# A change to a kernel

A Trainium2 kernel in Tile. Each change is traced through the code before it is run; then its result is given, and at the end why.

## The reference

~~~python
import numpy as np
import jax
import jax.numpy as jnp
def _softmax(x, axis=-1):
    return jax.nn.softmax(x, axis=axis)
def _gelu(x):
    return jax.nn.gelu(x, approximate=True)
def _silu(x):
    return jax.nn.silu(x)
def _sigmoid(x):
    return jax.nn.sigmoid(x)
def _layernorm(x, axis=-1, eps=1e-05):
    m = jnp.mean(x, axis=axis, keepdims=True)
    v = jnp.var(x, axis=axis, keepdims=True)
    return (x - m) / jnp.sqrt(v + eps)
def _scatter_add(tgt, idx, src, axis=0):
    return tgt.at[idx].add(src)
def _segment_sum(src, seg, n):
    return jax.ops.segment_sum(src, seg, n)
kernel_name = 'mk_gnn_preln_d2_gnn_r8_7d0ddf'
def setup_inputs(seed: int=0):
    np.random.seed(seed)
    _w = jnp.asarray
    def _rec_inputs():
        import jax
        import jax.numpy as jnp
        _gk = jax.random.key(seed)
        x = -0.0003019 + 1 * jax.random.normal(jax.random.fold_in(_gk, 1), (1250, 1024), jnp.float32)
        _s = jax.random.randint(jax.random.fold_in(_gk, 2), (20000,), 0, 1250, jnp.int32)
        _d = jax.random.randint(jax.random.fold_in(_gk, 3), (20000,), 0, 1250, jnp.int32)
        _loop = jnp.arange(1250, dtype=jnp.int32)
        src = jnp.concatenate([_s, _d, _loop])
        dst = jnp.concatenate([_d, _s, _loop])
        _o = jnp.argsort(dst, stable=True)
        src = src[_o]
        dst = dst[_o]
        edge_type_2 = jax.random.randint(jax.random.fold_in(_gk, 13), (41250,), 0, 2, jnp.int32)
        return (x, src, dst, edge_type_2)
    x, src, dst, edge_type_2 = _rec_inputs()
    def _L0_gnn_setup():
        import jax, jax.numpy as jnp
        import numpy as np
        D_MODEL = 1024
        D_FF = 286
        NUM_REL = 2
        EPS = 1e-06
        def t5_layer_norm(x, weight):
            var = jnp.mean(jnp.square(x.astype(jnp.float32)), axis=-1, keepdims=True)
            return weight * (x * jax.lax.rsqrt(var + EPS))
        def rgcn_conv(x, edge_index, edge_type, W_rel, W_root, bias):
            N = x.shape[0]
            src, dst = (edge_index[0], edge_index[1])
            h_src = x[src]
            out = x @ W_root + bias
            for r in range(NUM_REL):
                w = (edge_type == r).astype(x.dtype)
                msg = h_src @ W_rel[r] * w[:, None]
                sums = jax.ops.segment_sum(msg, dst, num_segments=N)
                cnt = jax.ops.segment_sum(w, dst, num_segments=N)
                out = out + sums / jnp.maximum(cnt, 1.0)[:, None]
            return out
        key = jax.random.key(seed)
        ks = jax.random.split(key, 8)
        N, E = (2500, 40000)
        hidden_states = jax.random.normal(ks[0], (N, D_MODEL), dtype=jnp.float32)
        edge_index = jax.random.randint(ks[1], (2, E), 0, N, dtype=jnp.int64)
        edge_type = jax.random.randint(ks[2], (E,), 0, NUM_REL, dtype=jnp.int64)
        ln_weight = jnp.ones((D_MODEL,), dtype=jnp.float32)
        W_rel = jax.random.normal(ks[3], (NUM_REL, D_MODEL, D_FF), dtype=jnp.float32) * (1.0 / np.sqrt(D_MODEL))
        W_root = jax.random.normal(ks[4], (D_MODEL, D_FF), dtype=jnp.float32) * (1.0 / np.sqrt(D_MODEL))
        conv_bias = jnp.zeros((D_FF,), dtype=jnp.float32)
        wo_weight = jax.random.normal(ks[5], (D_FF, D_MODEL), dtype=jnp.float32) * (1.0 / np.sqrt(D_FF))
        return {'hidden_states': hidden_states, 'edge_index': edge_index, 'edge_type': edge_type, 'ln_weight': ln_weight, 'W_rel': W_rel, 'W_root': W_root, 'conv_bias': conv_bias, 'wo_weight': wo_weight}
    _L0_gnn_all = _L0_gnn_setup()
    _L0_gnn_in = {k: v for k, v in _L0_gnn_all.items() if k in ('ln_weight', 'W_rel', 'W_root', 'conv_bias', 'wo_weight')}
    del _L0_gnn_all
    def _L1_gnn_setup():
        import jax, jax.numpy as jnp
        import numpy as np
        NEG_SLOPE = 0.1
        EPS = 1e-05
        key = jax.random.key(seed)
        k1, k2, k3, k4, k5 = jax.random.split(key, 5)
        N, E, DIN, DOUT = (1250, 20000, 1024, 1024)
        x = jax.random.normal(k1, (N, DIN), dtype=jnp.float32)
        W = jax.random.normal(k2, (DIN, DOUT), dtype=jnp.float32) * 0.02
        a = jax.random.normal(k3, (1, 2 * DOUT), dtype=jnp.float32) * 0.02
        src = jax.random.randint(k4, (E,), 0, N, dtype=jnp.int64)
        dst = jax.random.randint(k5, (E,), 0, N, dtype=jnp.int64)
        return {'x': x, 'W': W, 'a': a, 'src': src, 'dst': dst}
    _L1_gnn_all = _L1_gnn_setup()
    _L1_gnn_in = {k: v for k, v in _L1_gnn_all.items() if k in ('W', 'a')}
    del _L1_gnn_all
    return {'x': x, 'src': src, 'dst': dst, 'edge_type_2': edge_type_2, 'L0_gnn_ln_weight': _L0_gnn_in['ln_weight'], 'L0_gnn_W_rel': _L0_gnn_in['W_rel'], 'L0_gnn_W_root': _L0_gnn_in['W_root'], 'L0_gnn_conv_bias': _L0_gnn_in['conv_bias'], 'L0_gnn_wo_weight': _L0_gnn_in['wo_weight'], 'L1_gnn_W': _L1_gnn_in['W'], 'L1_gnn_a': _L1_gnn_in['a']}
def reference(x, src, dst, edge_type_2, L0_gnn_ln_weight, L0_gnn_W_rel, L0_gnn_W_root, L0_gnn_conv_bias, L0_gnn_wo_weight, L1_gnn_W, L1_gnn_a):
    import jax
    import jax.numpy as jnp
    def _L0_gnn_ref(hidden_states, edge_index, edge_type, ln_weight, W_rel, W_root, conv_bias, wo_weight):
        import jax, jax.numpy as jnp
        import numpy as np
        D_MODEL = 1024
        D_FF = 286
        NUM_REL = 2
        EPS = 1e-06
        def t5_layer_norm(x, weight):
            var = jnp.mean(jnp.square(x.astype(jnp.float32)), axis=-1, keepdims=True)
            return weight * (x * jax.lax.rsqrt(var + EPS))
        def rgcn_conv(x, edge_index, edge_type, W_rel, W_root, bias):
            N = x.shape[0]
            src, dst = (edge_index[0], edge_index[1])
            h_src = x[src]
            out = x @ W_root + bias
            for r in range(NUM_REL):
                w = (edge_type == r).astype(x.dtype)
                msg = h_src @ W_rel[r] * w[:, None]
                sums = jax.ops.segment_sum(msg, dst, num_segments=N)
                cnt = jax.ops.segment_sum(w, dst, num_segments=N)
                out = out + sums / jnp.maximum(cnt, 1.0)[:, None]
            return out
        norm_x = t5_layer_norm(hidden_states, ln_weight)
        y = jax.nn.elu(rgcn_conv(norm_x, edge_index, edge_type, W_rel, W_root, conv_bias))
        y = y @ wo_weight
        return hidden_states + y
    def _L1_gnn_ref(x, W, a, src, dst):
        import jax, jax.numpy as jnp
        import numpy as np
        NEG_SLOPE = 0.1
        EPS = 1e-05
        N = x.shape[0]
        d = W.shape[1]
        h = x @ W
        a_l, a_r = (a[0, :d], a[0, d:])
        al = h @ a_l
        ar = h @ a_r
        e = jnp.exp(-jax.nn.leaky_relu(al[src] + ar[dst], negative_slope=NEG_SLOPE))
        rowsum = jax.ops.segment_sum(e, src, num_segments=N)
        h_prime = jax.ops.segment_sum(e[:, None] * h[dst], src, num_segments=N)
        h_prime = h_prime / (rowsum[:, None] + EPS)
        return jax.nn.elu(h_prime)
    edge_index = jnp.stack([src, dst])
    h = jnp.maximum(_layernorm(x, axis=-1), 0.0)
    x = x + _L0_gnn_ref(h, edge_index, edge_type_2, L0_gnn_ln_weight, L0_gnn_W_rel, L0_gnn_W_root, L0_gnn_conv_bias, L0_gnn_wo_weight)
    h = jnp.maximum(_layernorm(x, axis=-1), 0.0)
    x = x + _L1_gnn_ref(h, L1_gnn_W, L1_gnn_a, src, dst)
    return x
_drawn_inputs = setup_inputs
def setup_inputs(seed=0):
    import zlib
    import numpy as np
    out = dict(_drawn_inputs(seed))
    spreads = {'L0_gnn_ln_weight': (1.0, 0.2), 'L0_gnn_conv_bias': (0.0, 0.1)}
    factors = {'L1_gnn_a': 8.0}
    for name, (base, spread) in spreads.items():
        noise = np.random.default_rng([zlib.crc32(name.encode()), seed]).standard_normal(out[name].shape)
        drawn = base * np.exp(spread * noise) if base else spread * noise
        out[name] = jnp.asarray(drawn.astype(out[name].dtype))
    for name, factor in factors.items():
        out[name] = (out[name] * factor).astype(out[name].dtype)
    return out
~~~

## The kernel

This version passes the check below. Parts that the changes do not touch are left out, as marked.

~~~python
from contextlib import ExitStack
import concourse.bass as bass
import concourse.tile as tile
from concourse import mybir
from concourse.masks import make_identity
from concourse._compat import with_exitstack
F32 = mybir.dt.float32
F16 = mybir.dt.float16
BF16 = mybir.dt.bfloat16
I32 = mybir.dt.int32
U16 = mybir.dt.uint16
AF = mybir.ActivationFunctionType
ALU = mybir.AluOpType
AX = mybir.AxisListType
PSUM = bass.MemoryType.PSUM
def _bcast_rows(ap, n_part, width, offset=0):
    return bass.AP(tensor=ap.tensor, offset=ap.offset + offset, ap=[[0, n_part], [1, width]])
F32R = mybir.dt.float32r
N = 1250
T = 10
ROWS = [min(128, N - t * 128) for t in range(T)]
PE_ = 125
J = 3
GE = J * PE_
NG = 110
W = 16
NPAD = 1280
def general_arm(tc, out_ctx, x, src, dst, etype, ln_w, w_rel, w_root, conv_bias, wo, w_gat, a_gat, out,
                ident, ones, eps5, eps6, const, wt, xs_full, cnt_raw):
    nc = tc.nc
    ctx = out_ctx
    N, D = x.shape
    E = src.shape[0]
    F = w_root.shape[1]
    P = 125
    T = N // P
    NCH = E // P
    QP = 110
    J = NCH // QP
    U = 8
    KD = D // 128
# ... lines 42 to 45 left out
    xs = [t_[:P] for t_ in xs_full]
    cnt = cnt_raw.bitcast(U16)[:P, :T * 2 * N].rearrange("p (t r n) -> p t r n", t=T, r=2)
    lnw = const.tile([128, KD], F32, name="lnw_g")
    bias = const.tile([P, F], F32, name="bias_g")
    wpool_ctx = ExitStack()
    wo_p = wpool_ctx.enter_context(tc.tile_pool(name="wo_p", bufs=1, side="right"))
    wcat = [w[:, :3 * F] for w in wt]
    wo_sb = wo_p.tile([128, 3, D], F32, name="wo_g")
    with ExitStack() as ec:
        ep = ec.enter_context(tc.tile_pool(name="ep", bufs=1))
# ... lines 56 to 76 left out
        meta = ep.tile([P, NCH + U, 2], F32, name="meta")
# ... lines 78 to 81 left out
        keys = ep.tile([P, T, 2, 128], F16, name="keys")
        nc.gpsimd.iota(keys, pattern=[[P, T], [N, 2], [1, 128]], base=-N, channel_multiplier=0,
                       allow_small_or_imprecise_dtypes=True)
# ... lines 85 to 92 left out
        lo = ep.tile([QP, J], F32, name="lo")
        nc.vector.tensor_reduce(lo, dstf, AX.X, ALU.min)
        nc.vector.tensor_scalar_add(lo, lo, -float(P))
        hi = ep.tile([QP, J], F32, name="hi")
# ... lines 97 to 102 left out
        ends = ep.tile([QP, 2, T, J], F32, name="ends")
# ... lines 104 to 108 left out
        with tc.tile_pool(name="eps", bufs=2, space=PSUM) as eps:
# ... lines 110 to 161 left out
    yh = ctx.enter_context(tc.tile_pool(name="yh", bufs=1))
    ps = ctx.enter_context(tc.tile_pool(name="ps", bufs=2, space=PSUM))
    sm = ctx.enter_context(tc.tile_pool(name="sm", bufs=4))
    def small(name):
        return sm.tile([P, 1], F32, name=name)
# ... lines 167 to 178 left out
        nc.scalar.activation(h, xt, AF.Relu, bias=nmr, scale=rstd)
        return h
    def transposed(work, h, scale):
        hT = work.tile([128, KD, P], F32, name="hT")
        for g in range(KD // 4):
            pt = ps.tile([128, 4, 128], F32, name="tp", bufs=4)
# ... lines 185 to 201 left out
    with tc.tile_pool(name="work1", bufs=1) as work:
# ... lines 203 to 215 left out
        def products(t, kept):
            hT, rms = kept
            py = ps.tile([P, 2, 512], F32, name="mm")
# ... lines 219 to 234 left out
    with tc.tile_pool(name="work2", bufs=1) as work:
# ... lines 236 to 243 left out
                    pt = ps.tile([128, 4, 128], F32, name="tp", bufs=4)
# ... lines 245 to 250 left out
        def means(t, both):
            pm = ps.tile([P, 2, 512], F32, name="mm")
# ... lines 253 to 258 left out
            for r in range(2):
                inv = small("inv")
# ... lines 261 to 271 left out
            pt = ps.tile([128, 4, 128], F32, name="tp", bufs=4)
# ... lines 273 to 277 left out
            po = ps.tile([P, 2, 512], F32, name="mm")
# ... lines 279 to 285 left out
    hs = {}
    n_al = const.tile([P, T], F32, name="n_al")
    n_ar = const.tile([P, T], F32, name="n_ar")
    with tc.tile_pool(name="work3", bufs=1) as work:
        a_sb = work.tile([P, 2, D], F32, name="a_sb", bufs=1)
        nc.scalar.dma_start(a_sb.rearrange("p a d -> p (a d)"), _bcast_rows(a_gat, P, 2 * D))
        def product(t, hT):
            ph = ps.tile([P, 2, 512], F32, name="mm")
# ... lines 294 to 297 left out
            hg = yh.tile([P, D], F32, name=f"h{t}", tag=f"yh{t}")
# ... lines 299 to 306 left out
    with tc.tile_pool(name="work4", bufs=1) as work:
        rows = work.tile([P, T, P], F32, name="rows", bufs=1)
        for g0 in range(0, T, 4):
            n = min(4, T - g0)
            pt = ps.tile([128, 4, 128], F32, name="tp", bufs=4)
# ... lines 312 to 315 left out
        def weights(s, _):
            cols = slice(s * P, (s + 1) * P)
            c = work.tile([P, T, P], F32, name="c")
            nc.vector.tensor_tensor(c, cnt[:, :, 0, cols], cnt[:, :, 1, cols], ALU.add)
            z = work.tile([P, T, P], F32, name="z")
            nc.vector.tensor_tensor(z, rows[:, s:s + 1, :].to_broadcast([P, T, P]),
                                    n_ar[:, :, None].to_broadcast([P, T, P]), ALU.add)
            nc.vector.scalar_tensor_tensor(z, z, 0.1, z, op0=ALU.mult, op1=ALU.min)
            nc.vector.scalar_tensor_tensor(z, c, 1e30, z, op0=ALU.mult, op1=ALU.min)
            nc.scalar.activation(z, z, AF.Exp)
            nc.vector.tensor_mul(c, c, z)
            return c
        def sums(s, c):
            pp = ps.tile([P, 2, 512], F32, name="mm")
            prs = ps.tile([128, 4, 128], F32, name="tp", bufs=4)
            for t in range(T):
                st, sp = t == 0, t == T - 1
                nc.tensor.matmul(prs[:P, 0, 0:1], c[:, t, :], ones[:P], start=st, stop=sp)
                for n in range(2):
                    nc.tensor.matmul(pp[:, n, :], c[:, t, :], hs[t][:, n * 512:(n + 1) * 512],
                                     start=st, stop=sp)
            inv = small("inv")
            nc.vector.tensor_scalar_add(inv, prs[:P, 0, 0:1], 1e-5)
            nc.vector.reciprocal(inv, inv)
            hp = work.tile([P, D], F32, name="hp")
            nc.vector.tensor_scalar(hp, pp.rearrange("p a b -> p (a b)"), inv, None, op0=ALU.mult)
            ex = work.tile([P, D], F32, name="ex")
            nc.vector.tensor_scalar_min(ex, hp, 0.0)
            nc.scalar.activation(ex, ex, AF.Exp)
            nc.vector.scalar_tensor_tensor(ex, ex, -1.0, xs[s], op0=ALU.add, op1=ALU.add)
            nc.vector.scalar_tensor_tensor(ex, hp, 0.0, ex, op0=ALU.max, op1=ALU.add)
# ... lines 347 to 353 stand in the diff
    F = w_root.shape[1]
# ... lines 355 to 360 stand in the diff
    ps = ctx.enter_context(tc.tile_pool(name="ps", bufs=2, space=PSUM))
    sm = ctx.enter_context(tc.tile_pool(name="sm", bufs=4))
    def small(name):
        return sm.tile([128, 1], F32, name=name)
    def bank(name, dtype=F32):
        return ps.tile([128, 4, 128], dtype, name=name, tag="tp", bufs=3)
    def own_bank(name):
        return ps.tile([128, 4, 128], F32, name=name, tag="own", bufs=1)
    def norm_relu(work, xt, n):
# ... lines 370 to 373 left out
        nc.vector.bn_aggr(mv[:n], st[:n])
        rstd = small("rstd")
        nc.scalar.activation(rstd[:n], mv[:n, 1:2], AF.Sqrt, bias=eps5[:n], scale=1.0)
# ... lines 377 to 383 stand in the diff
        hT = work.tile([128, KD, 128], F32, name="hT", bufs=2)
        for g in range(KD // 4):
            pt = bank("tp")
            for i in range(4):
                k = 4 * g + i
                nc.tensor.transpose(pt[:, i, :n], h[:n, k * 128:(k + 1) * 128], ident[:n, :n])
            o = hT[:, 4 * g:4 * g + 4, :n]
            if (g + turn) % 2 == 0:
                nc.scalar.activation(o, pt[:, :, :n], AF.Copy)
            else:
                nc.vector.tensor_copy(o, pt[:, :, :n])
        return hT
# ... lines 396 to 402 stand in the diff
        idle = own_bank("idle")
        for _ in range(12):
            nc.tensor.matmul(idle[:, 0, :], ident, ident, start=True, stop=True)
        loads(0)
        nc.sync.dma_start(rows, edges)
        nc.sync.dma_start(firsts_at, _bcast_rows(firsts, 128, NG))
        loads(1)
        work = c1.enter_context(tc.tile_pool(name="work1", bufs=2))
        c1.enter_context(tc.manual_schedule(
            engines={mybir.EngineType.PE, mybir.EngineType.DVE, mybir.EngineType.Activation}))
        los = {}
        def low_hots(q):
            los[q // 2] = hot.tile([PE_, 128, 2 * J], BF16, name="lo", bufs=2)
# ... lines 416 to 479 left out
                hTs[t] = work.tile([128, KD, 128], F32, name="hT", bufs=2), []
# ... lines 481 to 485 left out
        def scaled(t, g):
            n, (hT, pts) = ROWS[t], hTs[t]
            for i in range(4):
                k = 4 * g + i
                nc.scalar.activation(hT[:, k, :n], pts[g][:, i, :n], AF.Copy, scale=lnw[:, k:k + 1])
        def residual(t):
            n = ROWS[t]
            nc.gpsimd.dma_start(xs[t][:n], hs_.pop(t)[:n], accum_op=ALU.add)
        def first_part(t):
# ... lines 495 to 501 stand in the diff
                y0[:n].rearrange("p (a b) -> p a b", a=2), py[:n, :, F:F + HF], rms[:n],
                bias[:n].rearrange("p (a b) -> p a b", a=2), op0=ALU.mult, op1=ALU.add,
            )
            nc.scalar.activation(yb[:n, 0, :, :F], py[:n, :, :F], AF.Copy, scale=rms[:n])
            nc.gpsimd.memset(yb[:n, 0, :, F:F + 1], 1.0)
        def second_part(t):
            n, py, yb, rms = ROWS[t], pys.pop(t), ybs[t], rmss.pop(t)
            rest = work.tile([128, D], F32, name="rest", tag="rest", bufs=1)[:, :2 * F].rearrange("p (r f) -> p r f", r=2)
# ... lines 510 to 513 left out
        def third_part(t):
            n, rest, yb = ROWS[t], rests_.pop(t), ybs[t]
# ... lines 516 to 526 left out
        nc.vector.scalar_tensor_tensor(keys, block, float(W), d, op0=ALU.mult, op1=ALU.add)
# ... lines 528 to 589 left out
            pys[t] = ps.tile([128, 2, 512], F32, name="mm")
# ... lines 591 to 608 left out
                done = max(done, want)
        for part in (first_part, second_part, third_part):
            part(T - 1)
    wg = wt
# ... lines 613 to 625 stand in the diff
    os2 = [meta[:, 288 * i:288 * i + F] for i in range(2)]
    a_of = [turned("a").rearrange("p k n -> p (k n)") for _ in range(2)]
    def load_weights(k):
        nc.sync.dma_start(w2[k][:, :, :H], w_gat[k * 128:(k + 1) * 128, :].rearrange("p (h c) -> p h c", h=2))
# ... lines 630 to 633 left out
    for (f0, f1), w in zip(FB, wo_of):
        nc.sync.dma_start(w, wo[f0:f1, :])
    for i in range(4):
        nc.sync.dma_start(rest_w[32 * i:32 * i + FR], wo[256:F, :])
    for k in range(2, KD):
# ... lines 639 to 645 stand in the diff
        nc.vector.tensor_tensor(wo4[64:], rest_w[64:], high_w[64:], ALU.subtract)
    def score_column(k, i):
        nc.vector.scalar_tensor_tensor(spare.rearrange("p (h c) -> p h c", h=2), w2[k][:, :, :H], -1.0,
                                       a_of[i].rearrange("p (h c) -> p h c", h=2), op0=ALU.mult,
                                       op1=ALU.mult, accum_out=w2[k][:, i, H:])
    def means(t):
        n = ROWS[t]
        pm = ps.tile([128, 2, 512], F32, name="mm")
# ... lines 654 to 662 left out
        inv = sm.tile([128, 2], F32, name="inv2")
# ... lines 664 to 672 left out
    def elu(t, o):
# ... lines 674 to 679 left out
        high, low = r[:n, 0::2, :FR], r[:n, 1::2, :FR]
# ... lines 681 to 694 left out
    def way_back(t, turned_o):
        n = ROWS[t]
        oT, rT = turned_o
        po = ps.tile([128, 2, 512], F32, name="mm")
        for c in range(2):
            cs = slice(c * 512, (c + 1) * 512)
            for i in range(2):
                nc.tensor.matmul(po[:n, c, :], oT[:, i, :n], wo_of[i][:, cs], start=(i == 0), stop=False)
            nc.tensor.matmul(po[:n, c, :], rT[:, :n], wo4[:, cs], start=False, stop=True)
        return po
# ... lines 705 to 710 stand in the diff
    nc.vector.memset(score, 0.0)
    n_al, n_ar = score[:, 0, :], score[:, 1, :]
    rows = meta[:, D + 2:D + 2 + T * 128].rearrange("p (t n) -> p t n", t=T)
    def three(name):
# ... lines 715 to 728 stand in the diff
        for i, (c0, c1) in enumerate(CUTS):
            o = pp[:n, i, :c1 - c0] if i < 2 else p3[:n, :c1 - c0]
            for k in range(KD):
                nc.tensor.matmul(o, hT[:, k, :n], wg[k][:, c0:c1], start=(k == 0), stop=(k == KD - 1))
        new_h(t)
        hg = hs[t]
# ... lines 735 to 742 stand in the diff
    def weight_sums(k):
        nc.vector.tensor_tensor(t1s[k], w12[k], w11[k], ALU.subtract)
        nc.vector.tensor_tensor(t2s[k], w22[k], t1s[k], ALU.subtract)
        nc.vector.tensor_tensor(t4s[k], w21[k], t2s[k], ALU.subtract)
    def last_weight_sums():
        for k in range(KH):
# ... lines 749 to 762 left out
    def turn_second(i):
# ... lines 764 to 766 left out
        for g in range(2):
            pt = bank("tp")
            p["p2"].append(pt)
            for k in range(4):
                c = 4 * g + k
                nc.tensor.transpose(pt[:, k, :n], h[:n, c * 128:(c + 1) * 128], ident[:n, :n])
        p["s1"], p["s2"] = s12[:, 0], s12[:, 1]
        p["a2"] = turned("a2")
        nc.scalar.activation(p["a2"][:, 4:, :n], p["p2"][1][:, :, :n], AF.Copy)
        nc.vector.tensor_tensor(p["s1"][:, :, :n], p["p2"][0][:, :, :n], p["a2"][:, 4:, :n], ALU.add)
        nc.vector.tensor_tensor(p["s2"], p["s1"], p["a1"][:, :4, :], ALU.subtract)
# ... lines 778 to 784 stand in the diff
        c0, c1 = JS[j]
        for k in range(KH):
            nc.tensor.matmul(o[:a.shape[2], :c1 - c0], a[:, k, :], b[k][:, c0:c1], start=(start and k == 0),
                             stop=(k == KH - 1), skip_group_check=not start)
# ... lines 789 to 823 left out
    def p3(i, j):
# ... lines 825 to 827 left out
        nc.vector.tensor_tensor(o, o, u["z"][:, :u["m"]], ALU.add)
    def row(t):
        pt = bank("tp")
        nc.tensor.transpose(pt[:, 0, :], n_al[:, t:t + 1].to_broadcast([128, 128]), ident)
        nc.vector.tensor_copy(rows[:, t, :], pt[:, 0, :])
# ... lines 833 to 907 stand in the diff
    def turn(t):
        hTs[t] = transposed(work, hs_.pop(t), ROWS[t], 0)
    hs_ = {}
    columns = [(k, i) for k in range(KD) for i in range(2)]
    def some_columns(n):
        for _ in range(n):
            if columns:
                score_column(*columns.pop(0))
    with tc.manual_schedule(
            engines={mybir.EngineType.PE, mybir.EngineType.DVE, mybir.EngineType.Activation}):
# ... lines 918 to 934 left out
    norm(1)
    add_back(T - 2, way_back(T - 2, oTs.pop(T - 2)))
    oTs[T - 1] = turn_back(T - 1, os_.pop(T - 1))
# ... lines 938 to 943 stand in the diff
    add_back(T - 1, way_back(T - 1, oTs.pop(T - 1)))
# ... lines 945 to 956 stand in the diff
    p1(*order[0])
    for (i, j), after in zip(order, order[1:] + [None]):
        p2(i, j)
# ... lines 960 to 966 left out
        if after:
            p1(*after)
            if j == 1:
                turn_second(i + 1)
        p4(i, j)
        p3(i, j)
# ... lines 973 to 990 stand in the diff
    tc: tile.TileContext,
    x: bass.AP,
    src: bass.AP,
    dst: bass.AP,
    etype: bass.AP,
# ... lines 996 to 1007 left out
):
    nc = tc.nc
    D = x.shape[1]
    F = w_root.shape[1]
    KD = D // 128
# ... lines 1013 to 1021 stand in the diff
    def loads(part):
        if part == 0:
            for c in (slice(0, 512), slice(512, D)):
                nc.sync.dma_start(xs[0][:, c], x[:128, c])
        for k in range(1) if part == 0 else range(1, KD):
# ... lines 1027 to 1034 left out
    eps5 = const.tile([128, 1], F32, name="eps5")
    nc.vector.memset(eps5, 1e-5)
    eps6 = const.tile([128, 1], F32, name="eps6")
    nc.vector.memset(eps6, 1e-6)
    ones = const.tile([128, 1], F32, name="ones")
    lnw = const.tile([128, KD], F32, name="lnw")
    nc.scalar.dma_start(lnw, lnw_cols)
    nc.scalar.activation(ones, eps5, AF.Sqrt)
    bias = const.tile([128, F], F32, name="bias")
    ident = const.tile([128, 128], F32, name="ident")
    make_identity(nc, ident)
    n_odd = const.tile([1, 1], I32, name="n_odd")
    meta = const.tile([128, 2376], F32, name="meta")
    parts, at = [], 0
# ... lines 1049 to 1051 left out
    keys = parts[0].rearrange("p (q j) -> p q j", j=J)
    lows = parts[1].bitcast(F16).rearrange("p (q j) -> p q j", j=J)
    hot_ck = parts[2].bitcast(BF16).rearrange("p (q c) -> p q c", c=2 * T)
    iota_lo = parts[3].bitcast(F16).rearrange("p (l j) -> p l j", j=2 * J)
    nc.vector.memset(ones, 1.0)
    iota_key, iota_ck, ck = parts[4].bitcast(F16), parts[5].bitcast(F16), parts[6]
    firsts_at = meta[:, at - NG:at].bitcast(I32)
    nc.gpsimd.iota(iota_key, pattern=[[1, 2 * T * W]], base=0, channel_multiplier=0,
                   allow_small_or_imprecise_dtypes=True)
    nc.gpsimd.iota(iota_lo, pattern=[[1, 128], [0, 2 * J]], base=0, channel_multiplier=0,
                   allow_small_or_imprecise_dtypes=True)
    nc.gpsimd.iota(iota_ck, pattern=[[1, 2 * T]], base=1, channel_multiplier=0,
                   allow_small_or_imprecise_dtypes=True)
# ... lines 1065 to 1075 stand in the diff
        'L0_gnn_conv_bias', 'L0_gnn_wo_weight', 'L1_gnn_W', 'L1_gnn_a']
_OUTS = [((1250, 1024), 'float32')]
def _laid_out(inputs):
    import numpy as _np
# ... lines 1080 to 1087 left out
    }
def kernel(**inputs):
    import numpy as _np
    import concourse.bacc as _bacc
# ... lines 1092 to 1098 stand in the diff
    for name in inputs:
        a = _np.ascontiguousarray(inputs[name])
        arrays[f"in_{name}_dram"] = a
        args.append(nc.dram_tensor(f"in_{name}_dram", a.shape, _mybir.dt.from_np(a.dtype), kind="ExternalInput").ap())
    for i, (shape, dtype) in enumerate(_OUTS):
        dt = _mybir.dt.from_np(_np.dtype(dtype))
        args.append(nc.dram_tensor(f"out_{i}_dram", shape, dt, kind="ExternalOutput").ap())
# ... lines 1106 to 1110 left out
~~~

## The check

Each version is built for the chip and then run in the instruction-level simulator with its race detector on. The run must end, and the outputs must be finite and agree with the reference within bounds. A version can fail by a data race, a semaphore race, a deadlock, NaN or inf, wrong values, a read of memory that it has not written, or a refusal by the build. The simulator fills memory that was never written with NaN and refuses most reads of bytes that still belong to an earlier tile. Tile gives a tile its slot at its first write; tiles of one tag take their slots in the order in which the code first writes them, while other ready work may be reordered; a deadlock over slots is found when the kernel is built. The race detector takes semaphore waits and drains, with what follows from them, as order. Queue order serves between TensorE's matmuls and transposes, except in the row-tile case below; on another engine it does not order a compute instruction's write after an earlier compute instruction's read, whatever the distance. It also counts as data races, when nothing orders them, two engines on one PSUM bank and 32-partition quadrant, reads included; two matmuls from different row tiles of one tiling mode into one bank and quadrant; and two Pool instructions in which different Q7 cores both read or both write the same 16 partitions, the cores being counted from each operand's start partition. A wait on an engine's compute instruction covers its earlier compute instructions. Most reads of SBUF or PSUM bytes last written under another tensor's name are refused, padding included.

## Change 1, to the kernel above

~~~diff
--- before.py
+++ after.py
@@ -347,7 +347,7 @@
             nc.sync.dma_start(out[s * P:(s + 1) * P, :], ex)
         in_stages(weights, sums)
 def fast_arm(tc, ctx, edges, firsts, w_root, conv_bias, wo, w_gat, a_gat, out,
-             ident, eps5, eps6, lnw, const, wt, wcat, bias, xs, cnt_raw,
+             ident, eps5, eps6, lnw, const, big, wt, wcat, bias, xs, cnt_raw,
              meta, keys, lows, hot_ck, ck, firsts_at, n_odd, iota_lo, iota_key, iota_ck, loads):
     nc = tc.nc
     D = w_gat.shape[0]
@@ -355,6 +355,7 @@
     KD = D // 128
     HF = F // 2
     FB = [(0, 128), (128, 256)]
+    YW = T * 64 + D // 2 + 1
     cnt = cnt_raw.rearrange("p (h r n) -> p h r n", h=T, r=2)
     cnt_w = cnt_raw.rearrange("p (c n) -> p c n", n=NPAD)
     yh = ctx.enter_context(tc.tile_pool(name="yh", bufs=1))
@@ -377,7 +378,7 @@
         nc.vector.reciprocal(rstd[:n], rstd[:n])
         nmr = small("nmr")
         nc.vector.scalar_tensor_tensor(nmr[:n], mv[:n, 0:1], -1.0, rstd[:n], op0=ALU.mult, op1=ALU.mult)
-        h = work.tile([128, D], F32, name="h")
+        h = work.tile([128, T * 128], F32, name="h")[:, :D]
         nc.scalar.activation(h[:n], xt[:n], AF.Relu, bias=nmr[:n], scale=rstd[:n])
         return h
     def transposed(work, h, n, turn):
@@ -396,7 +397,7 @@
     y0s, ybs = {}, {}
     with ExitStack() as c1:
         hot = c1.enter_context(tc.tile_pool(name="hot", bufs=5))
-        room = [yh.tile([128, F + 3 * (F + 2)], F32, name=f"room{t}", tag=f"yh{t}") for t in (9, 8, 7)]
+        room = [yh.tile([128, YW], F32, name=f"room{t}", tag=f"yh{t}") for t in (9, 8, 7)]
         rows = room[0][:, :3 * NG * J].bitcast(I32).rearrange("p (i q j) -> p i q j", i=3, j=J)
         raw = rows[:PE_]
         first = firsts_at[:PE_]
@@ -495,7 +496,7 @@
             n, py = ROWS[t], pys[t]
             nc.vector.reciprocal(rmss[t][:n], rmss[t][:n])
             rms = rmss[t]
-            y = yh.tile([128, F + 3 * (F + 2)], F32, name=f"y{t}", tag=f"yh{t}")
+            y = yh.tile([128, YW], F32, name=f"y{t}", tag=f"yh{t}")
             y0, yb = y[:, :F], y[:, F:].bitcast(BF16).rearrange("p (s r f) -> p s r f", s=3, r=2)
             y0s[t], ybs[t] = y0, yb
             nc.vector.scalar_tensor_tensor(
@@ -613,13 +614,17 @@
     H = D // 2
     w2 = [w.rearrange("p (h c) -> p h c", h=2) for w in wg]
     work = ctx.enter_context(tc.tile_pool(name="work2", bufs=1))
+    dram = ctx.enter_context(tc.tile_pool(name="dram", bufs=1, space=bass.MemoryType.DRAM))
+    xd = [dram.tile([128, D], F32, name=f"xd{t}") for t in range(T)]
+    one = const.tile([128, 1], F32, name="one")
+    nc.vector.memset(one, 1.0)
     def long_tile(name):
         return work.tile([128, T * 128], F32, name=name, tag="z", bufs=2)
     def turned(name):
         return work.tile([128, KD, 128], F32, name=name, tag="hT", bufs=2)
     wo_of = [long_tile("wo")[:, :D], long_tile("wo")[:, :D]]
     FR = F - 256
-    rest_w = work.tile([128, D], F32, name="rest_w", tag="h")
+    rest_w = work.tile([128, T * 128], F32, name="rest_w", tag="h")[:, :D]
     nc.gpsimd.memset(rest_w, 0.0)
     rests = [meta[:, D + 128 * i:D + 128 * i + 128].rearrange("p (a b) -> p a b", a=4) for i in range(2)]
     nc.gpsimd.memset(meta[:, D:D + 256], 0.0)
@@ -639,7 +644,7 @@
         load_weights(k)
     spare = meta[:, D + 256:D + 256 + D]
     high_w = spare
-    wo4 = work.tile([128, D], F32R, name="wo4")
+    wo4 = work.tile([128, T * 128], F32R, name="wo4")[:, :D]
     def split_rest():
         nc.vector.tensor_scalar(high_w.bitcast(I32), rest_w.bitcast(I32), -4096, None, op0=ALU.bitwise_and)
         nc.vector.tensor_copy(wo4[:64], high_w[:64])
@@ -705,6 +710,7 @@
     def add_back(t, po):
         n = ROWS[t]
         nc.vector.tensor_add(xs[t][:n], xs[t][:n], po[:n].rearrange("p a b -> p (a b)"))
+        nc.sync.dma_start(xd[t][:n], xs[t][:n])
     CUTS = [(0, 342), (342, 684), (684, D + 2)]
     hs = {}
     score = const.tile([128, 2, T], F32, name="score")
@@ -715,14 +721,26 @@
         pp = ps.tile([128, 2, 512], F32, name="mm")
         return pp, bank(name).rearrange("p a b -> p (a b)")
     def new_h(t):
-        hg = yh.tile([128, D + 2], F32, name=f"h{t}", tag=f"yh{t}")
+        hg = big.tile([128, D + 2], F32, name=f"h{t}", tag=f"x{t + 1}") if t % 2 == 0 else long_tile("h")[:, :D + 2]
         hs[t] = hg
         return hg.rearrange("p (h c) -> p h c", h=2)
     def scores(t):
         n = ROWS[t]
         ends = hs[t].rearrange("p (h c) -> p h c", h=2)[:n, :, H]
         nc.vector.tensor_copy(score[:n, :, t], ends)
-        nc.gpsimd.memset(hs[t][:n, H:H + 1], 1.0)
+    CUT = 1.0 - 2.0 ** -13
+    HD = D // 2
+    hhs, parts = {}, []
+    def low(t):
+        return parts[0][:, t * D:t * D + D]
+    def parts_of(t):
+        n = ROWS[t]
+        h = hs.pop(t).rearrange("p (h c) -> p h c", h=2)[:n, :, :H]
+        if t not in hhs:
+            hhs[t] = big.tile([128, D + 2], F32R, name=f"hh{t}", tag=f"x{t}")
+        hh, hl = (v[:n].rearrange("p (h c) -> p h c", h=2) for v in (hhs[t][:, :D], low(t)))
+        nc.scalar.activation(hh, h, AF.Copy, scale=CUT / 4096.0)
+        nc.vector.scalar_tensor_tensor(hl, hh.bitcast(F32), -4096.0, h, op0=ALU.mult, op1=ALU.add)
     def product(t, hT):
         n = ROWS[t]
         pp, p3 = three("p3")
@@ -735,8 +753,16 @@
         nc.scalar.activation(hg[:n, :684].rearrange("p (a b) -> p a b", a=2), pp[:n, :, :342], AF.Copy)
         nc.vector.tensor_copy(hg[:n, 684:], p3[:n, :342])
         scores(t)
-    slots = [cnt[:, s, 0, :D + 2].bitcast(F32) for s in range(T)] + [meta[:, :H + 1], meta[:, H + 1:D + 2]]
-    t1s, t2s, t4s = slots[0:4], slots[4:8], slots[8:12]
+    by_dsts, slots, t1s, t2s, t4s = [], [], [], [], []
+    def new_places():
+        for s in range(T):
+            v = yh.tile([128, YW], F32, name=f"d{s}", tag=f"yh{s}")
+            by_dsts.append(v[:, :T * 64].bitcast(F16))
+            slots.append(v[:, T * 64:])
+        slots.extend([meta[:, :H + 1], meta[:, H + 1:D + 2]])
+        t1s.extend(slots[0:4])
+        t2s.extend(slots[4:8])
+        t4s.extend(slots[8:12])
     KH = KD // 2
     w11, w12 = ([w2[k][:, i, :] for k in range(KH)] for i in range(2))
     w21, w22 = ([w2[KH + k][:, i, :] for k in range(KH)] for i in range(2))
@@ -778,7 +804,9 @@
     def rest_of_pair(i):
         p, n = pairs[i], ROWS[2 * i + 1]
         nc.vector.tensor_tensor(p["a2"][:, :4, :n], p["a1"][:, :4, :n], p["p2"][0][:, :, :n], ALU.subtract)
-        p["s4"] = s4
+        s4 = (big.tile([128, D + 2], F32, name="s4", tag=f"x{2 * i}") if i < T // 2 - 1 else
+              work.tile([128, T * 128], F32, name="s4", tag="h"))
+        p["s4"] = s4[:, :KH * 128].rearrange("p (k n) -> p k n", k=KH)
         nc.vector.tensor_tensor(p["s4"], p["a1"][:, 4:, :], p["s2"], ALU.subtract)
     JS = [(0, 257), (257, H + 1)]
     def seventh(o, a, b, j, start):
@@ -833,75 +861,120 @@
     def by_dst(s):
         tot = cnt[:, s, 0, :]
         nc.vector.tensor_tensor(tot, tot, cnt[:, s, 1, :], ALU.add)
-        nc.sync.dma_start_transpose(cnt[:, s, 1, :].rearrange("p (t n) -> p t n", t=T), tot)
-    zs = {}
-    def weights(s, t0, t1):
-        if s not in zs:
-            zs[s] = long_tile("z").rearrange("p (t n) -> p t n", t=T)
-        c = cnt[:, s, 1, :].rearrange("p (t n) -> p t n", t=T)[:, t0:t1]
-        z = zs[s][:, t0:t1, :]
-        nc.vector.tensor_tensor(z, rows[:, s:s + 1, :].to_broadcast([128, t1 - t0, 128]),
-                                n_ar[:, t0:t1, None].to_broadcast([128, t1 - t0, 128]), ALU.add)
-        nc.vector.scalar_tensor_tensor(z, z, 0.1, z, op0=ALU.mult, op1=ALU.min)
-        nc.vector.scalar_tensor_tensor(z, c, 1e30, z, op0=ALU.mult, op1=ALU.min)
-        nc.scalar.activation(z, z, AF.Exp)
-        nc.vector.tensor_mul(z, c, z)
-    def finish(s, inv, parts):
+        nc.sync.dma_start_transpose(by_dsts[s].rearrange("p (t n) -> p t n", t=T), tot)
+    def place(ap, t0=0):
+        v = ap.rearrange("p (t n) -> p t n", n=128)
+        return t0, t0 + v.shape[1], v
+    def wide(name, tag):
+        return work.tile([128, T * 128], F32R, name=name, tag=tag)
+    sets, early = [{}, {}], []
+    def raw(s):
+        if s < 2:
+            return [place(early[0]), place(slots[s][:, :256], 8)]
+        return [place(slots[0][:, :HD]), place(slots[1][:, :HD], 4), place(slots[2][:, :256], 8)]
+    def tenth(s):
+        if s < 2:
+            return [place(early[1]), place(slots[s][:, 256:HD], 8)]
+        return [place(slots[3][:, :HD]), place(slots[4][:, :HD], 4), place(slots[2][:, 256:HD], 8)]
+    zsum = [bias[:, i * 128:i * 128 + 128] for i in range(2)]
+    def at(form, a, b):
+        for t0, t1, v in form:
+            if t0 <= a and b <= t1:
+                return v[:, a - t0:b - t0]
+    def each(a, b, *forms):
+        ends = sorted({a, b} | {e for f in forms for t in f for e in t[:2] if a < e < b})
+        for t0, t1 in zip(ends, ends[1:]):
+            yield t0, t1, [at(f, t0, t1) for f in forms]
+    def add_scores(s, a=0, b=T):
+        for t0, t1, (z,) in each(a, b, raw(s)):
+            nc.vector.tensor_tensor(z, rows[:, s:s + 1, :].to_broadcast([128, t1 - t0, 128]),
+                                    n_ar[:, t0:t1, None].to_broadcast([128, t1 - t0, 128]), ALU.add)
+    def take_tenth(s, a=0, b=T):
+        for t0, t1, (z, y) in each(a, b, raw(s), tenth(s)):
+            nc.scalar.activation(y, z, AF.Copy, scale=0.1)
+    def leaky(s, a=0, b=T):
+        for t0, t1, (z, y) in each(a, b, raw(s), tenth(s)):
+            nc.vector.tensor_tensor(z, z, y, ALU.min)
+    def exps(s, a=0, b=T):
+        for t0, t1, (z,) in each(a, b, raw(s)):
+            nc.scalar.activation(z, z, AF.Exp)
+    def times_counts(s, a=0, b=T):
+        for t0, t1, (z, c) in each(a, b, raw(s), [(0, T, by_dsts[s].rearrange("p (t n) -> p t n", t=T))]):
+            nc.vector.scalar_tensor_tensor(z, z, 3e38, c, op0=ALU.min, op1=ALU.mult)
+    def sum_weights(s):
+        z, y = raw(s), by_dsts[s].bitcast(F32).rearrange("p (t n) -> p t n", n=128)
+        add = nc.gpsimd.tensor_add
+        if s < 2:
+            add(y[:, :4], at(z, 0, 4), at(z, 4, 8))
+        else:
+            add(y[:, :4], z[0][2], z[1][2])
+        add(y[:, :2], y[:, :2], y[:, 2:4])
+        add(y[:, :2], y[:, :2], at(z, 8, 10))
+        add(zsum[s % 2], y[:, 0], y[:, 1])
+    def high_parts(s, a=0, b=T):
+        for t0, t1, (z, h) in each(a, b, raw(s), sets[s % 2]["h"]):
+            nc.scalar.activation(h, z, AF.Copy, scale=CUT)
+    def low_parts(s, a=0, b=T):
+        for t0, t1, (z, h, l) in each(a, b, raw(s), sets[s % 2]["h"], sets[s % 2]["l"]):
+            nc.vector.tensor_tensor(l, z, h.bitcast(F32), ALU.subtract)
+    def differences(s, a=0, b=T):
+        for t0, t1, (h, l, m) in each(a, b, *(sets[s % 2][i] for i in "hlm")):
+            nc.vector.scalar_tensor_tensor(m, l.bitcast(F32), -4096.0, h.bitcast(F32), op0=ALU.mult, op1=ALU.add)
+    def third_form(engine, t):
+        n = ROWS[t]
+        engine.tensor_tensor(hms[t][:n, :D], low(t)[:n].bitcast(F32), hhs[t][:n, :D].bitcast(F32), ALU.subtract)
+    sums_of = {}
+    def open_block(s, c, banks=None):
+        if banks is None:
+            p = ps.tile([128, 2, 512], F32, name="mm")
+            banks = p[:, 0, :], p[:, 1, :]
+        sums_of[s, c] = banks
+    def load_rest(s, c):
+        n, x = ROWS[s], buffers(s, c)[2]
+        nc.sync.dma_start(x[:n], xd[s][:n, c * HD:c * HD + HD])
+    def multiply(s, c, forms, a=0, b=T):
+        n, banks = ROWS[s], sums_of[s, c]
+        for t in range(a, b):
+            k = ROWS[t]
+            for f in forms:
+                h = low(t) if f == "l" else (hhs if f == "h" else hms)[t]
+                nc.tensor.matmul(banks[f == "m"][:n], at(sets[s % 2][f], t, t + 1)[:k, 0, :n],
+                                 h[:k, c * HD:c * HD + HD], start=(t == 0 and f in "hm"),
+                                 stop=(t == T - 1 and f in "lm"), skip_group_check=True)
+    rowsums, invs = {}, {}
+    def sum_rows(s):
+        rowsums[s] = own_bank("rowsum")
+        nc.tensor.matmul(rowsums[s][:ROWS[s], 0, 0:1], zsum[s % 2][:, :ROWS[s]], one, start=True, stop=True)
+    def inverse(s):
         n = ROWS[s]
-        low, high = wt[s % 2], wt[2 + s % 2]
-        for p, c0, c1 in parts:
-            shape = dict(a=p.shape[1]) if len(p.shape) == 3 else None
-            lo, hi = low[:n, c0:c1], high[:n, c0:c1]
-            if shape:
-                lo, hi = (v.rearrange("p (a b) -> p a b", **shape) for v in (lo, hi))
-            nc.vector.tensor_scalar(lo, p, inv[:n], 0.0, op0=ALU.mult, op1=ALU.min)
-            nc.scalar.activation(hi, p, AF.Relu, scale=inv[:n])
-        lo, hi = low[:n, :D + 1], high[:n, :D + 1]
-        low, high = (v[:n].rearrange("p (h c) -> p h c", h=2)[:, :, :H] for v in (low, high))
-        nc.scalar.activation(lo, lo, AF.Exp)
-        nc.gpsimd.tensor_add(high, high, xs[s][:n].rearrange("p (h c) -> p h c", h=2))
-        nc.vector.scalar_tensor_tensor(lo, lo, -1.0, hi, op0=ALU.add, op1=ALU.add)
-        nc.sync.dma_start(out[s * 128:s * 128 + n, :].rearrange("p (h c) -> p h c", h=2), low)
-    def finish_last(s, inv, p, h0, h1, c0, c1):
+        invs[s] = inv = small("inv")
+        nc.vector.tensor_scalar_add(inv[:n], rowsums.pop(s)[:n, 0, 0:1], 1e-5)
+        nc.vector.reciprocal(inv[:n], inv[:n])
+    def buffers(s, c):
+        return ends[3 * c:3 * c + 3]
+    def first_sum(s, c):
         n = ROWS[s]
-        lo, hi, x = (w[:n].rearrange("p (h c) -> p h c", h=2)[:, h0:h1, c0:c1]
-                     for w in (wt[s % 2], wt[2 + s % 2], xs[s]))
-        nc.vector.tensor_scalar(hi, p, inv[:n], 0.0, op0=ALU.mult, op1=ALU.max)
-        nc.scalar.activation(lo, p, AF.Exp, scale=inv[:n])
-        nc.vector.tensor_add(hi, hi, x)
-        nc.vector.scalar_tensor_tensor(lo, lo, 1.0, hi, op0=ALU.min, op1=ALU.add)
-        nc.sync.dma_start(out[s * 128:s * 128 + n, :].rearrange("p (h c) -> p h c", h=2)[:, h0:h1, c0:c1], lo)
-    def sums(s):
+        nc.scalar.activation(buffers(s, c)[0][:n], sums_of[s, c][0][:n], AF.Copy, scale=4097.0)
+    def join(s, c):
         n = ROWS[s]
-        z = zs.pop(s)
-        def inverse(rowsum):
-            inv = small("inv")
-            nc.vector.tensor_scalar_add(inv[:n], rowsum, 1e-5)
-            nc.vector.reciprocal(inv[:n], inv[:n])
-            return inv
-        if s < T - 1:
-            pp, p3 = three("p3")
-            for t in range(T):
-                for i, (c0, c1) in enumerate(CUTS):
-                    c1 = min(c1, D + 1)
-                    o = pp[:n, i, :c1 - c0] if i < 2 else p3[:n, :c1 - c0]
-                    nc.tensor.matmul(o, z[:ROWS[t], t, :n], hs[t][:ROWS[t], c0:c1], start=(t == 0),
-                                     stop=(t == T - 1))
-            finish(s, inverse(pp[:n, 1, H - 342:H - 341]), [(pp[:n, :, :342], 0, 684), (p3[:n, :341], 684, D + 1)])
+        r = buffers(s, c)[0][:n]
+        nc.vector.tensor_add(r, r, sums_of.pop((s, c))[1][:n])
+    def elu_parts(s, c, quick=False):
+        n = ROWS[s]
+        r, e, x = (v[:n] for v in buffers(s, c))
+        nc.gpsimd.tensor_scalar_add(x, x, -1.0)
+        nc.scalar.activation(e, r, AF.Exp, scale=invs[s][:n])
+        if quick:
+            nc.vector.tensor_scalar(r, r, invs[s][:n], 0.0, op0=ALU.mult, op1=ALU.max)
+            nc.vector.tensor_add(r, r, x)
         else:
-            nc.gpsimd.tensor_scalar_add(xs[s][:n], xs[s][:n], -1.0)
-            QH = 448
-            for i, (h0, h1, c0, c1) in enumerate([(1, 2, 0, QH), (0, 1, 0, QH), (0, 2, QH, H)]):
-                p = bank("p3").rearrange("p a b -> p (a b)")
-                o = p[:n, :QH + 1] if i == 0 else p[:n, :(h1 - h0) * (c1 - c0)]
-                for t in range(T):
-                    h = hs[t][:ROWS[t]]
-                    cols = h[:, H:H + 1 + QH] if i == 0 else h.rearrange("p (h c) -> p h c", h=2)[:, h0:h1, c0:c1]
-                    nc.tensor.matmul(o, z[:ROWS[t], t, :n], cols, start=(t == 0), stop=(t == T - 1))
-                if i == 0:
-                    inv = inverse(o[:, 0:1])
-                    o = o[:, 1:]
-                finish_last(s, inv, o.rearrange("p (h c) -> p h c", h=h1 - h0), h0, h1, c0, c1)
+            nc.scalar.activation(r, r, AF.Relu, scale=invs[s][:n])
+            nc.gpsimd.tensor_add(r, r, x)
+    def put_out(s, c):
+        n = ROWS[s]
+        r, e, x = (v[:n] for v in buffers(s, c))
+        nc.vector.scalar_tensor_tensor(e, e, 1.0, r, op0=ALU.min, op1=ALU.add)
+        nc.sync.dma_start(out[s * 128:s * 128 + n, c * HD:c * HD + HD], e)
     os_, oTs, hTs = {}, {}, {}
     def norm(t):
         hs_[t] = norm_relu(work, xs[t], ROWS[t])
@@ -938,6 +1011,7 @@
     turn(1)
     norm(2)
     with tc.issue_after(copied[T - 1]):
+        new_places()
         for s in range(T):
             by_dst(s)
     product(0, hTs.pop(0))
@@ -945,12 +1019,16 @@
     with tc.issue_after(copied[T - 1]):
         for k in range(KH):
             weight_sums(k)
-    s12 = work.tile([128, 2, KH, 128], F32, name="s12", tag="wo4")
-    s4 = long_tile("s4")[:, :KH * 128].rearrange("p (k n) -> p k n", k=KH)
+    s12 = work.tile([128, T * 128], F32, name="s12", tag="wo4")[:, :D].rearrange("p (i k n) -> p i k n", i=2, k=KH)
+    parts.append(big.tile([128, T * NPAD], F32R, name="parts", tag="cnt"))
+    for i, f in enumerate("lh"):
+        sets[0][f] = [place(parts[0][:, T * D + i * T * 128:T * D + (i + 1) * T * 128])]
     turn_first(1)
     norm(3)
     product(1, hTs.pop(1))
     last_weight_sums()
+    for t in range(2):
+        parts_of(t)
     turn_second(1)
     rest_of_pair(1)
     order = [(i, j) for i in range(1, T // 2) for j in range(2)]
@@ -973,18 +1051,115 @@
         if j == 1:
             if after:
                 rest_of_pair(i + 1)
-            for t in (2 * i, 2 * i + 1):
-                scores(t)
-            for t in range(0 if i == 1 else 2 * i, 2 * i + 2):
-                row(t)
+            if after:
+                for t in (2 * i, 2 * i + 1):
+                    scores(t)
+                    parts_of(t)
+                for t in range(0 if i == 1 else 2 * i, 2 * i + 2):
+                    row(t)
             if i == T // 2 - 2:
-                weights(0, 0, T - 2)
-    weights(0, T - 2, T)
-    weights(1, 0, T)
-    for s in range(T):
-        if s >= 1 and s + 1 < T:
-            weights(s + 1, 0, T)
-        sums(s)
+                early += [big.tile([128, D + 2], F32, name="early", tag="x8")[:, :D], long_tile("early")[:, :D]]
+                for s in range(2):
+                    add_scores(s, 0, T - 2)
+                    take_tenth(s, 0, T - 2)
+                    leaky(s, 0, T - 2)
+                    exps(s, 0, T - 2)
+                    times_counts(s, 0, T - 2)
+                    if s == 0:
+                        high_parts(s, 0, T - 2)
+                        low_parts(s, 0, T - 2)
+    ends = [slots[i][:, :HD] for i in range(5, 9)] + [meta[:, i * HD:i * HD + HD] for i in range(2)]
+    hms = {k: big.tile([128, D + 2], F32R, name=f"hm{k}", tag=f"w{k}") for k in range(T - 2)}
+    A, B = T - 2, T
+    with tc.manual_schedule(
+            engines={mybir.EngineType.PE, mybir.EngineType.DVE, mybir.EngineType.Activation}):
+        for t in range(4):
+            third_form(nc.gpsimd, t)
+        for c in range(2):
+            open_block(0, c)
+            load_rest(0, c)
+        multiply(0, 0, "hl", 0, A)
+        for t in (A, A + 1):
+            scores(t)
+        hhs[A] = work.tile([128, KD * 128], F32R, name="hh8", tag="hT", bufs=2)
+        parts_of(A)
+        hhs[A + 1] = big.tile([128, D + 2], F32R, name="hh9", tag="x9")
+        parts_of(A + 1)
+        sets[1]["h"], sets[1]["l"] = [place(wide("zh", "wo4"))], [place(wide("zl", "h"))]
+        high_parts(1, 0, A)
+        low_parts(1, 0, A)
+        for t in (A, A + 1):
+            row(t)
+        multiply(0, 1, "hl", 0, A)
+        for s in range(2):
+            add_scores(s, A, B)
+            take_tenth(s, A, B)
+        for s in range(2):
+            leaky(s, A, B)
+            exps(s, A, B)
+        for s in range(2):
+            times_counts(s, A, B)
+            sum_weights(s)
+            high_parts(s, A, B)
+        for i in (1, 0):
+            sets[i]["m"] = [place(work.tile([128, T * 128], F32R, name="zm", tag="z", bufs=2))]
+        for s in range(2):
+            low_parts(s, A, B)
+        hms[A] = work.tile([128, KD * 128], F32R, name="hm8", tag="hT", bufs=2)
+        hms[A + 1] = big.tile([128, D + 2], F32R, name="hm9", tag="x8")
+        differences(0)
+        for t in range(4, T):
+            third_form(nc.vector, t)
+        pair = [bank("tp").rearrange("p a b -> p (a b)") for _ in range(2)]
+        open_block(1, 0, pair)
+        multiply(1, 0, "hl", 0, A)
+        for s, c in ((0, 0), (0, 1), (1, 0)):
+            multiply(s, c, "hl", A, B)
+        first_sum(0, 0)
+        multiply(0, 0, "m")
+        sum_rows(0)
+        for s in range(T):
+            if s:
+                if s + 1 < T:
+                    high_parts(s + 1)
+                if s > 1:
+                    open_block(s, 0)
+                join(s - 1, 1)
+                elu_parts(s - 1, 1)
+                if s + 1 < T:
+                    low_parts(s + 1)
+                    differences(s + 1)
+                put_out(s - 1, 1)
+            if s + 2 < T:
+                add_scores(s + 2)
+                take_tenth(s + 2)
+            if s:
+                load_rest(s, 0)
+                if s > 1:
+                    multiply(s, 0, "hl")
+                first_sum(s, 0)
+                multiply(s, 0, "m")
+                sum_rows(s)
+                open_block(s, 1)
+                load_rest(s, 1)
+                multiply(s, 1, "hl")
+            else:
+                differences(1)
+            join(s, 0)
+            inverse(s)
+            elu_parts(s, 0)
+            if s + 2 < T:
+                leaky(s + 2)
+                exps(s + 2)
+            put_out(s, 0)
+            if s + 2 < T:
+                times_counts(s + 2)
+                sum_weights(s + 2)
+            first_sum(s, 1)
+            multiply(s, 1, "m")
+        join(T - 1, 1)
+        elu_parts(T - 1, 1, quick=True)
+        put_out(T - 1, 1)
 @with_exitstack
 def gnn_kernel(
     ctx: ExitStack,
@@ -1013,9 +1188,11 @@
     assert x.shape[0] == N and NG * GE == src.shape[0] and F % 2 == 0
     const = ctx.enter_context(tc.tile_pool(name="const", bufs=1))
     big = ctx.enter_context(tc.tile_pool(name="big", bufs=1))
-    xs = [big.tile([128, D], F32, name=f"x{t}", tag=f"x{t}") for t in range(T)]
-    cnt_raw = big.tile([128, 2 * T * NPAD], F16, name="cnt")
-    wt = [big.tile([128, D + 2], F32, name=f"w{k}") for k in range(KD)]
+    def large_tiles():
+        return ([big.tile([128, D + 2], F32, name=f"x{t}", tag=f"x{t}")[:, :D] for t in range(T)],
+                big.tile([128, 2 * T * NPAD], F16, name="cnt", tag="cnt"),
+                [big.tile([128, D + 2], F32, name=f"w{k}", tag=f"w{k}") for k in range(KD)])
+    xs, cnt_raw, wt = large_tiles()
     wcat = [w[:, :3 * F].rearrange("p (r f) -> p r f", r=2) for w in wt]
     def load_x(t):
         nc.sync.dma_start(xs[t][:ROWS[t]], x[t * 128:t * 128 + ROWS[t], :])
@@ -1065,11 +1242,12 @@
     nc.gpsimd.memset(cnt_raw.rearrange("p (c n) -> p c n", n=NPAD)[:, :, N:], 0.0)
     with ExitStack() as arm:
         fast_arm(tc, arm, edges, firsts, w_root, conv_bias, wo, w_gat, a_gat, out, ident, eps5, eps6, lnw, const,
-                 wt, wcat, bias, xs, cnt_raw, meta, keys, lows, hot_ck, ck, firsts_at, n_odd, iota_lo, iota_key, iota_ck,
+                 big, wt, wcat, bias, xs, cnt_raw, meta, keys, lows, hot_ck, ck, firsts_at, n_odd, iota_lo, iota_key, iota_ck,
                  loads)
     odd = nc.values_load(n_odd, min_val=0, max_val=8192)
     with tc.If(odd > 0):
         with ExitStack() as arm:
+            xs, cnt_raw, wt = large_tiles()
             general_arm(tc, arm, x, src, dst, etype, ln_w, w_rel, w_root, conv_bias, wo, w_gat, a_gat, out,
                         ident, ones, eps5, eps6, const, [w[:, :D] for w in wt], xs, cnt_raw)
 _INS = ['x', 'src', 'dst', 'edge_type_2', 'L0_gnn_ln_weight', 'L0_gnn_W_rel', 'L0_gnn_W_root',
@@ -1092,7 +1270,8 @@
     import concourse.tile as _tile
     from concourse import mybir as _mybir
     from concourse.bass_utils import run_bass_kernel_spmd as _run
-    nc = _bacc.Bacc("TRN2", target_bir_lowering=False, num_devices=1)
+    nc = _bacc.Bacc("TRN2", target_bir_lowering=False, num_devices=1,
+                      dynamic_dma_scratch_size=8192)
     inputs = {name: _np.asarray(inputs[name]) for name in _INS}
     inputs.update(_laid_out(inputs))
     arrays, args = {}, []
~~~

### Trace

1. Diff order.
 - `fast_arm` gains `big`; `YW = T*64 + D//2 + 1` = 640+512+1 = 1153 floats sizes the `yh{t}` rooms, `y{t}` and later `d{t}`.
 - `h`, `rest_w`, `wo4` and `s12` become 1280-column tiles; `xd` DRAM tiles and `one` are new.
 - `new_h` uses tag `x{t+1}` for even t and `z` for odd t; `parts_of` makes `hh{t}` on `x{t}` and low parts in `parts`, tag `cnt`.
 - `slots` and `by_dsts` move into `d{s}`; `s4` moves to `x{2i}` or `h`.
 - The attention stage is rewritten: `raw`, `tenth`, `sets`, `sum_weights`, `multiply`, `first_sum`, `join`, `elu_parts`, `put_out`.
 - `early` takes tags `x8` and `z`; `hm{k}` takes `w{k}`; `large_tiles` is called again for the general arm; the DMA scratch becomes 8192.

2. Sizes. The y tail is 1153-286 = 867 floats = 1734 bf16, so `"p (s r f)"` with s=3, r=2 gives f = 289 where it was 288. The printed accesses `:F` and `F:F+1` stay inside 289, and bf16 may start at any 2-byte address. The users in the third part are left out. `parts` is 10*1280*4 = 51200 bytes, and `cnt` is 2*10*1280*2 = 51200 bytes. Low parts fill columns 0..10240, and set 0's l and h fill 10240..12800: exact fit.

3. Space. The growth is 1024 bytes per copy of `h`, 1024 for `wo4`, and, with slots padded to 32 bytes, 320 bytes each for `x` and `yh`, against 8192 bytes of scratch given back. This is small; the total cannot be formed from the printed lines.

4. Does any reused `x` tag wait for a later reader? x1: `xs[1]` is last read by `norm(1)` and the `xd` store, then h0 by `product(0)`, then hh1. `parts_of(0)` pops h0 before `parts_of(1)` writes hh1. x2: `xs[2]`, then s4 of pair 1, then hh2, written after pair 1's products. x8: `xs[8]`, `early[0]`, then hm9, written by `third_form` after `sum_weights(1)`. x9: `xs[9]`, h8, hh9, with `parts_of(8)` ahead of it. No cycle is visible in these.

5. Tag z, two slots. The wo tiles go, then h1, h3, h5, h7, `early[1]` and h9 share them. h7 is read by `parts_of(7)` before `early[1]` is written. `early[1]` is last read by `leaky(1, 0, 8)`, and h9 by `parts_of(9)`; both precede `differences(0)` and `differences(1)`, which first write the two zm tiles. This closes on the code order.

6. Arithmetic. hh = h*CUT/4096 and hl = h-4096hh; zh = z*CUT, zl = z-zh. The m form is (zh-4096zl)(hl-hh). Bank 0 times 4097 plus bank 1 is 4097(zh hh + zl hl) + zh hl - zh hh - 4096 zl hl + 4096 zl hh = (zh+zl)(4096hh+hl). That is z·h, so the three-product scheme holds.

7. Accumulation flags. Bank 0: t=0, form h has start; form l at t=0 does not and adds onto the set bits. Bank 1: only m, start at t=0, stop at t=9. The two sums use separate banks, so one group's start does not clear the other's bits (the Trainium skill, PSUM page: `first_mm` clears the whole bank in the quadrants written). Rows sum into the `own` bank with a single matmul.

8. Operand legality. The Pool instructions `third_form`, `sum_weights`, `tensor_scalar_add` and `tensor_add` touch SBUF only. `join` on VectorE reads one PSUM operand and one SBUF operand. `zsum` in `bias` needs 256 of 286 columns, and before that `bias` is last used by `elu`. `by_dsts[s]` as fp32 is 640 floats = 5 blocks, of which 4 are used.

9. Weights of the first two blocks. `raw(s)` for s<2 returns `[place(early[0]), place(slots[s][:, :256], 8)]`. For s=0, t in 0..8 is `early[0]`, t in 8..10 is `slots[0]`. For s=1, t in 0..8 is again `early[0]`, and only the last two blocks differ (`slots[1]`). Does anything need set 0's first eight blocks after s=1 overwrites them?

10. Run the early loop. s=0: `add_scores(0,0,8)` writes `early[0]`; `take_tenth`, `leaky`, `exps` and `times_counts` finish it there. `high_parts(0,0,8)` and `low_parts(0,0,8)` copy it into `sets[0]`, which saves the products. s=1: `add_scores(1,0,8)` writes the same 1024 columns of `early[0]` and makes them block 1's weights. Tile orders this write after the s=0 reads, so there is no race. No `sum_weights(0)` stands between the two.

11. Later readers in the manual region. `high_parts(1,0,A)` and `low_parts(1,0,A)` read `early[0]` with block 1's values, which is right. Then `times_counts(0,8,10)` completes `slots[0]`, and `sum_weights(0)` runs `add(y[:, :4], at(z, 0, 4), at(z, 4, 8))` with z = `raw(0)`, so both inputs are `early[0]`. These bytes hold block 1's weights. The next adds bring in `at(z, 8, 10)` from `slots[0]`, block 0's own.

12. Follow the value. `zsum[0]` = block 1's weights for t=0..7 plus block 0's for t=8,9. `sum_rows(0)` multiplies it by `one`, so row n of `rowsums[0]` is 8 blocks of source 128+n plus two blocks of source n. `inverse(0)` takes its reciprocal, and `elu_parts(0,0)` and `elu_parts(0,1)` use it as the scale. The numerator, from `sets[0]`, is block 0's own. Output rows 0..127 are therefore divided by a foreign row sum.

13. Could the mismatch be small? The weights are exp(-leaky(al[src]+ar[dst])) with `L1_gnn_a` multiplied by 8, and al[src] and the edges differ between source n and source 128+n. The ratio varies per row by a large factor. No printed line refreshes `zsum[0]` before use; `sum_weights(2)` writes it later, for block 2. `sum_weights(1)` reads `early[0]` and `slots[1]`, both block 1's, so that row sum is right.

14. For s>=2, `raw(s)` is `slots[0..2]`, and block s+2's `add_scores` comes after block s+1's `high_parts` and `low_parts`; `sum_weights(s+2)` runs in the same trip as its own `times_counts`. The sharing fault is confined to s=0. Finiteness: the minimum with 3e38 precedes the count product, and the wrong row sum stays positive, so the result is finite but wrong.

15. Weighing. Tag cycles, bank flags and operand rules close on the printed lines; the lines using yb's 289 pitch and those of p1..p4 are unseen. The one certain fault on every schedule is the row sum of the first block, taken from a buffer the second block has overwritten. The forecast is a run that ends with finite outputs, with rows 0..127 out of bounds.

Verdict before the run: it gives wrong values (chance of passing: 7 in 100).

### Result

The version gave wrong values.

~~~text
output 0 (1250, 1024): relative error 2.641e-02 (under 2e-2 is asked for); farthest at (81, 322): 9.297002792358398 for 5.645579814910889
~~~

## Trying a fix

Steps 10 to 12 found this fault: `sum_weights(0)` reads `early[0]` after block 1 took it. Element (81, 322) lies in rows 0..127, where a foreign row sum fits 9.297 against 5.646 and the 2.641e-02. A repair can fold block 0's first eight blocks before the overwrite.

~~~diff
--- before.py
+++ after.py
@@ -902,11 +902,15 @@
         for t0, t1, (z, c) in each(a, b, raw(s), [(0, T, by_dsts[s].rearrange("p (t n) -> p t n", t=T))]):
             nc.vector.scalar_tensor_tensor(z, z, 3e38, c, op0=ALU.min, op1=ALU.mult)
+    def fold_weights(s):
+        z, y = raw(s), by_dsts[s].bitcast(F32).rearrange("p (t n) -> p t n", n=128)
+        if s < 2:
+            nc.gpsimd.tensor_add(y[:, :4], at(z, 0, 4), at(z, 4, 8))
+        else:
+            nc.gpsimd.tensor_add(y[:, :4], z[0][2], z[1][2])
     def sum_weights(s):
         z, y = raw(s), by_dsts[s].bitcast(F32).rearrange("p (t n) -> p t n", n=128)
         add = nc.gpsimd.tensor_add
-        if s < 2:
-            add(y[:, :4], at(z, 0, 4), at(z, 4, 8))
-        else:
-            add(y[:, :4], z[0][2], z[1][2])
+        if s >= 2:
+            fold_weights(s)
         add(y[:, :2], y[:, :2], y[:, 2:4])
         add(y[:, :2], y[:, :2], at(z, 8, 10))
@@ -1066,4 +1070,5 @@
                     exps(s, 0, T - 2)
                     times_counts(s, 0, T - 2)
+                    fold_weights(s)
                     if s == 0:
                         high_parts(s, 0, T - 2)
~~~

The first add now reads block 0's weights before `add_scores(1, 0, 8)` overwrites them. It fills floats 0..511 of `by_dsts[s]`, the fp16 counts of t=0..7, already used; the counts of t=8 and t=9 sit in floats 512..639 and survive for `times_counts(s, A, B)`. No tile or slot is added, only one more wait on Pool. The remaining risk is a smaller numerical fault hidden by the row sums, which seems unlikely. Chance of passing: 90 in 100.

The patched version passed the check.

The run confirms that the patch cures the fault: with block 0's fold issued first, the outputs meet the bounds; the patched version was not run on a chip. With it, `add_scores(1, 0, T - 2)` also waits for that fold on Pool. Block 1's fold did not need to move, and no run moved block 0's fold alone. Another place is `raw(s)`, with a buffer of its own for block 1; that is untried, and the printed lines do not show whether there is room for it.

## Why change 1 failed

Tile orders a read and a write of the same bytes of a tile as the code writes them, and a read that comes after an overwrite gets the newer value without any race. Before the change, `zs[s]` gave each block its own `long_tile("z")`, and the row sum came from the same matmuls on it, through the column of ones in `hs[t]`. A chip executing the same ordered program would compute the same wrong row sum; not run.

The trace in hindsight. The forecast was right. Steps 9 to 12 decided it. Step 13 did not compute the large factor that it states, and the reported 2.641e-02 is not far above the bound of 2e-2. Step 3 formed no space total, and the run's reaching an output comparison settles that doubt. The left-out users of the 289 pitch and p1..p4 are settled only as far as the check of the patched version exercises them.

To carry over. When a change lets two loop trips share a scratch buffer, list every later reader of the first trip's value, the row sum as well as the product parts, and check that each reads before the second trip writes.
